# A change to a kernel

A Trainium2 kernel in raw Bass. Each change is traced through the code before it is run; then its result is given, and at the end why.

## The inputs

The reference program's inputs, by name, type and shape:

~~~text
x: float32 [8, 512, 256]
ctx_1024: float32 [8, 512, 256]
L0_xattn_Wq: float32 [256, 256]
L0_xattn_bq: float32 [256]
L0_xattn_Wk: float32 [256, 256]
L0_xattn_bk: float32 [256]
L0_xattn_Wv: float32 [256, 256]
L0_xattn_bv: float32 [256]
L0_xattn_Wo: float32 [256, 256]
L0_xattn_bo: float32 [256]
L0_ffn_W1: float32 [8, 1024, 256]
L0_ffn_b1: float32 [8, 1024]
L0_ffn_W2: float32 [8, 256, 1024]
L0_ffn_b2: float32 [8, 256]
~~~

## The kernel

This version passes the check below. Parts that the changes do not touch are left out, as marked.

~~~python
from contextlib import ExitStack
import concourse.bass as bass
from concourse import mybir
F32 = mybir.dt.float32
F32R = mybir.dt.float32r
ALU = mybir.AluOpType
ACT = mybir.ActivationFunctionType
AX = mybir.AxisListType
P = 128
B = 8
S = 512
D = 256
H = 16
HD = D // H
INTER = 1024
C = S // P
F = D // P
# ... lines 18 to 25 stand in the diff
HALF = 64
KN, KS = HALF - 1, HALF
PAIRS = H // 2
LAST = B - 1
B2_STEPS = 11
WQ, WK, WV, WO = range(4)
SPLITS = ((0, 0), (1, 0), (0, 1))
# ... lines 33 to 43 stand in the diff
QK_BANKS, WO_BANKS, V_BANKS = CHAIN_BANKS[:4], CHAIN_BANKS[4:6], CHAIN_BANKS[6:]
YT_BANKS = (1, 2)
Z_BANKS = (1, 2)
W21_BANKS = (0, 1)
MAXT_BANKS = (2, 1, 2, 0)
CHAIN_UNITS = ((2, 2, 3, 3, 4, 4), (5, 6, 7, 7, 7, 8), (10, 10, 11, 11, 11, 12), (14, 15, 15, 15, 15, 15), (18, 19, 19, 19, 19, 20), (21, 22, 22, 23, 24, 24), (27, 27, 27, 27, 28, 28), (29, 30, 30, 31, 31, 31), (34, 34, 35, 35, 36, 36))
# ... lines 50 to 56 stand in the diff
EVEN_AT = (19, 49)
MASK_AT = (29, 60)
HI_AT = (8, 13, 17, 20)
LO_AT = (9, 15, 19, 21)
W21_HI_AT = (2, 4)
B2_AT = 3
W21_LO_AT = (3, 4)
ATTN_AT = (51, 15)
# ... lines 65 to 81 stand in the diff
LAST_SUMS_BANK, LAST_INV_BANK = 3, 7
LAST_YT_BANKS = (4, 5)
LAST_Z_BANKS = (0, 1, 3, 7)
LAST_WARM_BANK = 3
def xattn_ffn(nc, x, xT, ctxT, wqT, bq, wkT, bk, wvT, bv, woT, bo, w1, b1, w2T, b2, out):
    with ExitStack() as stack:
        def sb(name, shape, dt=F32):
            return stack.enter_context(nc.sbuf_tensor(name, shape, dt))
        def pb(name):
            return stack.enter_context(nc.psum_tensor(name, [P, S], F32))
        def sem(name):
            return stack.enter_context(nc.semaphore(name))
        ident = sb("ident", [P, P])
        ones = sb("ones", [P, P])
        pick = sb("pick", [P, 4, 2])
# ... lines 97 to 105 left out
        x_in = sb("x_in", [P, C, D])
        ctx_hi = sb("ctx_hi", [P, F, S], F32R)
        ctx_lo = sb("ctx_lo", [P, F, S], F32R)
# ... lines 109 to 115 stand in the diff
        normedT_lo = sb("normedT_lo", [P, F, S], F32R)
        stats = [sb(f"stats{i}", [P, C, 6]) for i in range(2)]
        mean_var = [sb(f"mean_var{i}", [P, C, 2]) for i in range(2)]
        var_eps = [sb(f"var_eps{i}", [P, C]) for i in range(2)]
        norm_in = [sb(f"norm_in{i}", [P, 2, C]) for i in range(2)]
        rstd = [norm_in[i][:, 0, :] for i in range(2)]
        shift = [norm_in[i][:, 1, :] for i in range(2)]
        hi = sb("hi", [P, 2, 2, S], F32R)
        lo = sb("lo", [P, 2, 2, S], F32R)
        qs = sb("qs", [P, PAIRS, S], F32R)
        ks = sb("ks", [P, PAIRS, S], F32R)
        v_nat = sb("v_nat", [P, C, D])
# ... lines 128 to 134 stand in the diff
        odd_sum = sb("odd_sum", [P, S])
        sums = sb("sums", [P, 32])
        inv_small = sb("inv_small", [P, 32])
        inv_sum = sb("inv_sum", [P, S])
        attnT_hi = sb("attnT_hi", [P, 2, S], F32R)
        attnT_lo = sb("attnT_lo", [P, 2, S], F32R)
# ... lines 141 to 146 left out
        b2_all = [sb(f"b2_all{i}", [P, D]) for i in range(2)]
        w21_hi = [sb(f"w21_hi{i}", [P, F, D], F32R) for i in range(2)]
# ... lines 149 to 154 stand in the diff
        pv_bank = pb("pv")
        misc = [pb("misc0"), pb("misc1"), pb("misc2")]
        misc += st_bank + nat_bank + [pv_bank]
# ... lines 158 to 163 stand in the diff
        stacked = [sem(f"stacked{g}") for g in range(QUADS)]
        max_rows = sem("max_rows")
# ... lines 166 to 172 left out
        dve_set = sem("dve_set")
# ... lines 174 to 176 left out
        pv_done = sem("pv_done")
        maxT_done = sem("maxT_done")
        xT_done = sem("xT_done")
# ... lines 180 to 183 left out
        xn_ready = sem("xn_ready")
# ... lines 185 to 187 left out
        qk_first = sem("qk_first")
        qk_done = sem("qk_done")
        v_done = sem("v_done")
# ... lines 191 to 198 left out
        yT_done = sem("yT_done")
        z_done = sem("z_done")
        w21_done = sem("w21_done")
        exp_done = sem("exp_done")
        xT_ready = sem("xT_ready")
        yT_ready = sem("yT_ready")
        hi_ready = sem("hi_ready")
        yT_hi = sem("yT_hi")
        ctx_hi_ready = sem("ctx_hi_ready")
# ... lines 208 to 214 left out
        b2_ready = sem("b2_ready")
        w21_ready = sem("w21_ready")
        max_done = sem("max_done")
        lo_ready = sem("lo_ready")
        max_ready = sem("max_ready")
        v_ready = sem("v_ready")
# ... lines 221 to 225 left out
        aggr_done = [sem("xaggr_done"), sem("yaggr_done")]
        root_step = [sem("xroot_step"), sem("yroot_step")]
        rstd_ready = [sem("xrstd_ready"), sem("yrstd_ready")]
        norm_ready = [sem("xnorm_ready"), sem("ynorm_ready")]
        v_stacked = sem("v_stacked")
        attn_ready = sem("attn_ready")
        ctx_ready = sem("ctx_ready")
# ... lines 233 to 249 left out
                  ((nc.sync, "sp"), (nc.vector, "dve"), (nc.gpsimd, "pool"), (nc.tensor, "pe"))}
# ... lines 251 to 254 left out
        def st_of(u, prep):
            return (st_bank + nat_bank)[u % 4] if not prep and u >= LAST_ST else st_bank[u % 2]
# ... lines 257 to 265 left out
        def wait(eng, s, value):
            if not (isinstance(value, int) and value <= 0):
                eng.wait_ge(s, value)
        def wait_apart(eng, s, value):
            wait(eng, s, value)
            if not isinstance(value, int):
                eng.sem_inc(passed[eng.engine], 1)
# ... lines 273 to 282 left out
        def _(sp):
            def load_x(b):
                wait_apart(sp, stat_done[0], 4 * b)
                sp.dma_start(x_in[:, :, :], x[b].rearrange("(p c) d -> p c d", c=C)).then_inc(x_loaded, 16)
# ... lines 287 to 289 left out
            def save_ln(b):
                wait_apart(sp, rstd_ready[0], b + 1)
                wait_apart(sp, ln_ready, 16 * (b - 1))
                sp.dma_start(ln_dram.rearrange("t (p c) -> p t c", c=C), norm_in[0][:, :, :]).then_inc(ln_saved, 16)
# ... lines 294 to 299 stand in the diff
                sp.dma_start(ctx_in[:, :, :], ctxT[b].rearrange("f p s -> p f s")).then_inc(ctx_loaded, 16)
            def load_y(b):
                wait_apart(sp, stored, 32 * b)
                sp.dma_start(y[:, :, :], x[b].rearrange("(c p) d -> p c d", p=P)).then_inc(y_loaded, 16)
            def load_ffn(b, half):
                if half == 0:
                    wait_apart(sp, w21_done, b)
                    wait_apart(sp, b2_part_ready, b)
                part = slice(4 * half, 4 * half + 4)
                sp.dma_start(w1_in[:, part, :],
                             w1[b].rearrange("(p o) d -> p o d", o=OC)[:, part, :]).then_inc(ffn_loaded, 16)
                sp.dma_start(w2_in[:, part, :],
                             w2T[b].rearrange("(p o) d -> p o d", o=OC)[:, part, :]).then_inc(ffn_loaded, 16)
            def load_bias(b):
                sp.dma_start(b1_in[:, :], b1[b].rearrange("(p o) -> p o", o=OC)).then_inc(ffn_loaded, 16)
                sp.dma_start(b2_in[:, :], b2[b].rearrange("(a d) -> a d", a=1)).then_inc(ffn_loaded, 16)
            def stack_keys(b, g, order=QK_ORDER):
                wait_apart(sp, st_done, UNITS * (b - 1) + 16 * g + 16)
                wait_apart(sp, lo_ready, 4 * b + order.index((1, g // 2)) + 1)
                spread_heads(ks, 1, g)
            def stack_queries(b, g, order=QK_ORDER):
                wait_apart(sp, st_done, UNITS * (b - 1) + 16 * g + 16)
                wait_apart(sp, lo_ready, 4 * b + order.index((0, g // 2)) + 1)
                spread_heads(qs, 0, g)
            def spread_slot(dst, which, g, slot):
                rows = slice(64 * (g % 2), 64 * (g % 2) + 64)
                src = (hi, lo)[SLOTS[slot][which]]
                sp.dma_start(dst[slot:P:4, 2 * g:2 * g + 2, :].bitcast(F32),
                             src[rows, which, g // 2, :].bitcast(F32)).then_inc(stacked[g], 16)
# ... lines 329 to 331 left out
            def store_max(b, g):
                wait_apart(sp, max_ready, 4 * b + g + 1)
                wait_apart(sp, st_done, UNITS * (b - 1) + 16 * g + 16)
                dst = qs[KN:P:HALF, 2 * g:2 * g + 2, :].bitcast(F32)
                sp.dma_start(dst.rearrange("a h (c t) -> a (h c) t", c=C),
                             max_hi[:, :].bitcast(F32)).then_inc(max_rows, 16)
# ... lines 338 to 362 left out
            def turn(b, odd, post, prep, load):
# ... lines 364 to 374 left out
                if load:
                    load_xT(b + 2)
                if prep:
                    stack_keys(b + 1, 0)
# ... lines 379 to 389 stand in the diff
                    stack_keys(b + 1, 1)
                    stack_queries(b + 1, 1)
                gather_sums(b, 0)
                if load:
                    load_ctx(b + 2)
# ... lines 395 to 400 stand in the diff
                if post:
                    store_out(b - 1, 0)
                    store_out(b - 1, 1)
                if prep:
                    store_max(b + 1, 0)
# ... lines 406 to 408 left out
            sp.dma_start(x_in[:, :, :], x[0].rearrange("(c p) d -> p c d", p=P)).then_inc(x_loaded, 16)
            load_ctx(0)
            load_w(WK, wkT, const_k)
            sp.dma_start(bqk[:, 1, :], bk).then_inc(const_k, 16)
            load_w(WQ, wqT, const_q)
            sp.dma_start(bq_in[:, :], bq).then_inc(const_q, 16)
            load_w(WV, wvT, const_in)
# ... lines 416 to 446 stand in the diff
            sp.wait_ge(stored, 32 * B)
        @block.tensor
        def _(pe):
            mm = nc.tensor.matmul
            def rows(t):
                return slice(HALF * t, HALF * t + HALF)
            def stay_warm(n, bank):
                for _ in range(n):
                    mm(misc[bank][:, 0:P], ones[:, :], ident[:, :], start=True, stop=True)
# ... lines 456 to 463 left out
            def st(b, u, prep):
# ... lines 465 to 469 left out
                wait(pe, exp_done, UNITS * b + u - (3 if not prep and u >= LAST_ST + 2 else 1))
                mm(st_of(u, prep)[:, :], ks[rows(jp), 2 * g + jj, kc * P:(kc + 1) * P], qs[rows(jp), 2 * g + jj, :],
                   start=True, stop=True).then_inc(st_done, 1)
            def pv(b, n):
                g, kc = n // 4, n % 4
# ... lines 475 to 479 left out
                    else:
                        wait(pe, odd_copied, pair)
# ... lines 482 to 488 stand in the diff
                for n, (i, j) in enumerate(SPLITS):
                    last = mm(dst, left[i], right[j], start=start and n == 0, stop=stop and n == 2)
                return last
            def halves(pair, *index):
                return [t[index] for t in pair]
            ALL = slice(None)
            def transposeT(bank, f):
                for c in range(C):
                    last = nc.tensor.transpose(misc[bank][:, c * P:(c + 1) * P],
# ... lines 498 to 504 stand in the diff
                                   halves(src, ALL, f, ALL), start=(f == 0), stop=(f == F - 1))
                last.then_inc(qk_first, 1)
            def first_v(c, bank):
                for f in range(F):
                    last = product(misc[bank][:, (c % 2) * D:(c % 2 + 1) * D],
                                   halves((ctx_hi, ctx_lo), ALL, f, slice(c * P, (c + 1) * P)),
                                   halves((w_hi, w_lo), ALL, WV, f, ALL), start=(f == 0), stop=(f == F - 1))
                return last
# ... lines 513 to 550 left out
            def link_begin(b, k, post, prep):
                if prep:
                    if k == 0:
                        wait(pe, ctx_ready, b + 2)
# ... lines 555 to 562 stand in the diff
                        wait(pe, lo_ready, 4 * (b + 1) + k - 2)
                    if k == 6:
                        wait(pe, lo_ready, 4 * (b + 1) + 4)
                        wait(pe, max_ready, 4 * b + 3)
                if post:
                    if k == 4:
                        wait(pe, attn_ready, 2 * b - 1)
                        wait(pe, w21_ready, b + 1)
                        if prep:
                            wait(pe, b2_ready, b + 1)
                    if k == 5:
# ... lines 574 to 579 stand in the diff
                    wait(pe, qk_half, 4 * b + i + 1)
# ... lines 581 to 596 left out
            def z_step(b, odd, n):
# ... lines 598 to 600 left out
                for k in range(3):
                    for t in range(2):
                        half = t ^ phase
# ... lines 604 to 623 left out
            def w21_step(b, n, with_b2):
# ... lines 625 to 638 left out
            def w21_begin(b, post):
                wait(pe, ffn_loaded, 96 * (b + 2))
                wait(pe, max_ready, 4 * b + 4)
                wait(pe, lo_ready, 4 * (b + 1) + 3)
# ... lines 643 to 648 stand in the diff
                        w21_step(b, n, prep)
# ... lines 650 to 662 stand in the diff
                            if prep:
                                wait(pe, lo_ready, 4 * (b + 1) + 4)
                            wait_apart(pe, max_done, UNITS * b + 48)
                        maxT_half(b, 2, t)
                for n, at in enumerate(YT_UNITS):
                    if post and at == u:
                        if n == 0:
                            wait(pe, y_ready, 2 * b)
                            wait(pe, max_ready, 4 * b + 3)
                            if prep:
                                wait(pe, v_ready, 2 * (b + 1) + 1)
                            wait_apart(pe, norm_ready[1], 4 * b)
# ... lines 675 to 695 left out
                for t, at in enumerate(MAXT_UNITS[0]):
                    if prep and at == u:
                        if t == 0:
                            wait(pe, v_ready, 2 * (b + 1) + 1)
# ... lines 700 to 703 left out
            def turn(b, odd, post, prep, load):
                for u in range(UNITS):
# ... lines 706 to 708 left out
                    for n, at in enumerate(PV_UNITS):
                        if post and at == UNITS + u:
                            pv(b - 1, n)
                    for n, at in enumerate(PV_UNITS):
# ... lines 713 to 751 stand in the diff
            for n, at in enumerate(PV_UNITS):
                if at >= UNITS:
                    pv(LAST, n)
            pe.wait_ge(last_comb, 1)
            pe.wait_ge(exp_done, UNITS * B)
# ... lines 757 to 760 left out
            pe.wait_ge(attn_ready, 2 * LAST + 1)
            pe.wait_ge(max_done, UNITS * B)
            pe.wait_ge(out_ready, 2 * LAST)
# ... lines 764 to 783 left out
            for f in range(F):
                transposeT(LAST_YT_BANKS[f], f).then_inc(yT_done, 1)
            stay_warm(6, 6)
            for c in range(C):
                for f in range(F):
                    if c == 0:
                        pe.wait_ge(yT_ready, 2 * LAST + f + 1)
# ... lines 791 to 793 left out
        def _(act):
            def exp(b, u, prep):
# ... lines 796 to 803 stand in the diff
            def yT_copy(b, f):
                wait(act, yT_done, b + 1)
# ... lines 806 to 812 stand in the diff
            def hi_half(b, i):
                which, m = QK_ORDER[i]
# ... lines 815 to 817 left out
                act.activation(hi[:, which, m, :], misc[QK_BANKS[i]][:, :], ACT.Identity,
                               bias=bqk[:, which, m:m + 1]).then_inc(hi_ready, 1)
            def even_quad(b, pair):
                n = 2 * b + pair
                wait(act, pv_done, 16 * b + 8 * pair + 4)
                wait(act, sums_in, 32 * n)
                act.activation(even_sum[:, :], pv_bank[:, :], ACT.Copy).then_inc(even_out, 1)
            def mask_even(b, pair):
# ... lines 826 to 828 left out
                act.activation(even_ctx[:, :], even_sum[:, :], ACT.Copy,
                               scale=half_lo[:, 0:1]).then_inc(even_masked, 1)
# ... lines 831 to 836 left out
            def normalise(which, src, c0, c1):
                for c in range(c0, c1):
                    act.activation(normed[:, c, :], src[:, c, :], ACT.Identity, bias=shift[which][:, c:c + 1],
                                   scale=rstd[which][:, c:c + 1]).then_inc(norm_ready[which], 1)
            def b2_copy(b, odd):
                wait(act, w21_done, b + 1)
                wait(act, yb_ready, b - 1)
                act.activation(b2_all[odd][:, :], misc[W21_BANKS[0]][:, D:2 * D], ACT.Copy).then_inc(b2_ready, 1)
            def w21_copy(b, odd, f):
                wait(act, w21_done, b + 1)
                wait(act, z_done, b - 1)
                act.activation(w21_hi[odd][:, f, :], misc[W21_BANKS[f]][:, 0:D], ACT.Copy).then_inc(w21_hi_ready, 1)
            def ctx_split(b):
# ... lines 850 to 859 stand in the diff
                wait(act, divided, n + 1)
                wait(act, wo_done, 2 * b)
                act.activation(attnT_hi[:, pair, :], pair_ctx[:, :], ACT.Copy).then_inc(attn_hi_ready, 1)
            def turn(b, odd, post, prep, load):
                for u in range(UNITS):
# ... lines 865 to 876 stand in the diff
                        if prep and at == u:
                            hi_half(b + 1, i)
                    for pair, at in enumerate(EVEN_AT):
# ... lines 880 to 884 left out
                    if not prep and u == 57:
                        wait(act, sums_in, 32 * (2 * b + 1))
                        wait(act, odd_out, 2 * b + 1)
                        act.activation(odd_sum[:, :], even_sum[:, :], ACT.Copy,
                                       scale=half_hi[:, 0:1]).then_inc(last_even, 1)
                    if u == ODD_AT[0]:
                        odd_quad(b, 0)
                    for c, at in enumerate(NORM_AT):
# ... lines 893 to 903 stand in the diff
                        x_split(b + 2)
                    if load and u == CTX_SPLIT_AT:
# ... lines 906 to 935 stand in the diff
            act.wait_ge(rstd_ready[1], B)
            normalise(1, y, 3, C)
            act.wait_ge(z_done, LAST)
            for f in range(F):
                act.wait_ge(yT_done, LAST + f + 1)
                act.activation(normedT_hi[:, f, :], misc[LAST_YT_BANKS[f]][:, :], ACT.Copy).then_inc(yT_hi, 1)
        @block.vector
        def _(dve):
# ... lines 944 to 956 left out
            def statistics(which, src, c0, c1):
                for c in range(c0, c1):
                    dve.bn_stats(stats[which][:, c, :], src[:, c, :]).then_inc(stat_done[which], 1)
            def aggregate(which, b):
                wait(dve, stat_done[which], 4 * b + 4)
                wait_apart(dve, rstd_ready[which], b)
                for c in range(C):
                    dve.bn_aggr(mean_var[which][:, c, :], stats[which][:, c, :]).then_inc(aggr_done[which], 1)
            def lo_part(b, i, order, bank):
                which, m = order[i]
                wait(dve, hi_ready, 4 * b + i + 1)
                dve.scalar_tensor_tensor(lo[:, which, m, :], misc[bank][:, :], bqk[:, which, m:m + 1],
                                         hi[:, which, m, :].bitcast(F32), ALU.add,
                                         ALU.subtract).then_inc(lo_ready, 1)
            def rest(dst, src, hi_part, done):
                dve.tensor_tensor(dst, src, hi_part.bitcast(F32), ALU.subtract).then_inc(done, 1)
# ... lines 973 to 979 left out
            def w21_rest(b, odd, f, with_b2):
# ... lines 981 to 988 left out
            def w_rest(w):
                wait(dve, w_hi_ready, (WK, WQ, WV, WO).index(w) + 1)
                dve.scalar_tensor_tensor(w_lo[:, w], w_in[:, w], SCALE if w == WQ else 1.0,
                                         w_hi[:, w].bitcast(F32), ALU.mult, ALU.subtract).then_inc(w_ready, 1)
            def v_copy(b, half, bank):
                wait(dve, v_done, 2 * b + half + 1)
                wait(dve, v_stacked, 4 * b)
                dve.tensor_tensor(v_nat[:, 2 * half:2 * half + 2, :],
                                  misc[bank][:, :].rearrange("p (c d) -> p c d", c=2), bv_all[:, :, :].to_broadcast([P, 2, D]),
                                  ALU.add).then_inc(v_ready, 1)
# ... lines 999 to 1025 left out
            def turn(b, odd, post, prep, load):
                for u in range(UNITS):
                    for row, n in nats_of(b, u, post, prep):
                        row_max(row, n)
                    for c, at in enumerate(STATS_AT):
                        if load and at == u:
                            if c == 0:
                                wait(dve, x_loaded, 16 * (b + 3))
                                wait(dve, aggr_done[0], 4 * (b + 2))
                            statistics(0, x_in, c, c + 1)
                    if load and u == AGGR_AT[0]:
                        aggregate(0, b + 2)
                    if post:
                        if u == JOIN_AT[1]:
                            join(b - 1, 1)
# ... lines 1041 to 1048 stand in the diff
                        if prep and at == u:
                            lo_part(b + 1, i, QK_ORDER, QK_BANKS[i])
                    if u == MAX_AT[2]:
                        max_halves(b, 2)
                    for half, at in enumerate(Y_AT):
# ... lines 1054 to 1069 left out
                    for half, at in enumerate(OUT_AT):
                        if post and at == u:
# ... lines 1072 to 1080 stand in the diff
            dve.tensor_reduce(half_hi[:, :], halves[:, 1], AX.XY, ALU.add).then_inc(dve_set, 1)
# ... lines 1082 to 1113 stand in the diff
            dve.scalar_tensor_tensor(odd_sum[:, :], pv_bank[:, :], half_lo[:, 0:1], odd_sum[:, :],
                                     ALU.mult, ALU.add).then_inc(last_comb, 1)
            dve.wait_ge(even_masked, 2 * B)
            dve.wait_ge(attn_ready, 2 * LAST + 1)
            dve.scalar_tensor_tensor(pair_ctx[:, :], pv_bank[:, :], half_hi[:, 0:1], even_ctx[:, :],
                                     ALU.mult, ALU.add).then_inc(odd_out, 1)
            dve.wait_ge(last_sums, 1)
            dve.wait_ge(inv_saved, 32 * (2 * LAST + 1))
            dve.reciprocal(inv_small[:, :], misc[LAST_SUMS_BANK][:, 0:32]).then_inc(recip_ready, 1)
            dve.wait_ge(recip_ready, 2 * B)
            dve.tensor_copy(even_sum[:, :].rearrange("p (k i) -> p k i", i=HD),
                            inv_small[:, :].unsqueeze(2).to_broadcast([P, 32, HD])).then_inc(last_recip, 1)
            dve.wait_ge(last_inv, 1)
            dve.wait_ge(odd_out, 2 * B)
            dve.wait_ge(wo_done, 2 * LAST)
            dve.tensor_tensor(pair_ctx[:, :], pair_ctx[:, :], misc[LAST_INV_BANK][:, :],
                              ALU.mult).then_inc(divided, 1)
# ... lines 1131 to 1133 left out
            dve.wait_ge(aggr_done[1], 4 * LAST)
# ... lines 1135 to 1138 left out
                dve.wait_ge(last_y, c + 1)
                dve.bn_stats(stats[1][:, c, :], y[:, c, :]).then_inc(stat_done[1], 1)
# ... lines 1141 to 1146 stand in the diff
            for f in range(F):
                yT_rest(LAST, f, LAST_YT_BANKS[f])
            for c in range(C):
# ... lines 1150 to 1154 left out
        def _(pool):
            def inverse_root(which, b):
                wait(pool, aggr_done[which], 4 * b + 4)
                if which:
                    wait_apart(pool, norm_ready[1], 4 * b)
# ... lines 1160 to 1173 left out
            def v_stack(b, g):
                wait(pool, v_ready, 2 * b + 2)
                wait_apart(pool, pv_done, 16 * (b - 1) + 4 * g + 4)
                at = 16 * (g % 2)
                pool.tensor_copy(vs[:, :, 4 * g:4 * g + 4, at:at + 16],
                                 v_nat[:, :, 64 * g:64 * g + 64].rearrange("p c (h d) -> p c h d", h=4))\
                    .then_inc(v_stacked, 1)
# ... lines 1181 to 1190 left out
            def ctx_rest(b):
                wait(pool, ctx_hi_ready, b + 1)
                pool.tensor_tensor(ctx_lo[:, :, :], ctx_in[:, :, :], ctx_hi[:, :, :].bitcast(F32),
                                   ALU.subtract).then_inc(ctx_ready, 1)
            def x_norm(b):
                wait(pool, xT_loaded, 16 * b)
                wait(pool, ln_ready, 16 * b)
                pool.tensor_tensor(xT_in[:, :, :], xT_in[:, :, :], ln_bc[:, 0:1, :].to_broadcast([P, F, S]),
                                   ALU.mult).then_inc(xn_step, 1)
                wait(pool, xn_step, b)
                pool.tensor_tensor(xT_in[:, :, :], xT_in[:, :, :], ln_bc[:, 1:2, :].to_broadcast([P, F, S]),
                                   ALU.add).then_inc(xn_ready, 1)
            def x_rest(b):
                wait(pool, xT_hi_ready, b)
                pool.tensor_tensor(xT_lo[:, :, :], xT_in[:, :, :], xT_hi[:, :, :].bitcast(F32),
                                   ALU.subtract).then_inc(xT_ready, 1)
# ... lines 1207 to 1217 left out
            def b2_parts(b):
# ... lines 1219 to 1237 left out
            def turn(b, odd, post, prep, load):
                if post:
                    v_stack(b, 3)
                    divide(b - 1, 1)
# ... lines 1242 to 1251 stand in the diff
                    v_stack(b + 1, 0)
                    v_stack(b + 1, 1)
# ... lines 1254 to 1263 stand in the diff
            pool.wait_ge(pool_set, 1)
            pool.affine_select(out=ident[:, :], in_=ident[:, :], compare_op=ALU.not_equal, fill=1.0, base=0,
                               pattern=[[-1, P]], channel_multiplier=1).then_inc(pool_set, 1)
            pool.wait_ge(pool_set, 3)
            pool.memset(qs[:, :, :].bitcast(F32), 0.0).then_inc(rows_set, 1)
# ... lines 1269 to 1283 stand in the diff
def kernel(**inputs):
    import numpy as np
# ... lines 1286 to 1317 left out
~~~

## The check

Each version is built for the chip and then run in the instruction-level simulator with its race detector on. The run must end, and the outputs must be finite and agree with the reference within bounds. A version can fail by a data race, a semaphore race, a deadlock, NaN or inf, wrong values, a read of memory that it has not written, or a refusal by the build. The simulator fills memory that was never written with NaN and refuses most reads of bytes that still belong to an earlier tile.

## Change 1, to the kernel above

~~~diff
--- before.py
+++ after.py
@@ -18,8 +18,9 @@
 OC = INTER // P
 QUADS = H // 4
 UNITS = QUADS * 16
-LEAD = 28
-FIRST_LEAD = 26
+LEAD = 24
+FIRST_LEAD = 21
+PROBS = 4
 EPS = 1e-5
 SCALE = float(HD) ** -0.5
 SLOTS = ((0, 0), (1, 0), (0, 1))
@@ -33,11 +34,10 @@
 ST_HEADS = ((0, 0), (0, 1), (1, 0), (1, 1))
 NAT_HEADS = ((0, 1), (0, 0), (1, 1), (1, 0))
 STACKS = 2 * len(SLOTS) * 16
-FIRST_ORDER = ((1, 0), (1, 1), (0, 0), (0, 1))
 QK_ORDER = ((1, 0), (0, 0), (1, 1), (0, 1))
-FIRST_BANKS = (0, 1, 5, 6)
+FIRST_BANKS = (0, 1, 3, 4)
 FIRST_XT_BANKS = (3, 4)
-FIRST_V_BANKS = (2, 7)
+FIRST_V_BANKS = (0, 7)
 CHAIN = (("qk", 0), ("qk", 1), ("qk", 2), ("qk", 3), ("wo", 0), ("wo", 1), ("v", 0), ("v", 1))
 LINKS = len(CHAIN)
 CHAIN_BANKS = (2, 0, 1, 2, 0, 1, 2, 0)
@@ -50,7 +50,7 @@
 YT_UNITS = (36, 36, 36, 36, 38, 38, 39, 39)
 Z_UNITS = (43, 43, 43, 43, 47, 47, 47, 48)
 W21_UNITS = (51, 51, 52, 52, 52, 53, 55, 55, 59, 59, 60, 63, 63, 63, 63, 66)
-MAXT_UNITS = ((54, 55), (6, 7), (23, 24), (39, 40))
+MAXT_UNITS = ((57, 58), (9, 10), (25, 26), (41, 42))
 PV_UNITS = tuple(4 * n + 5 for n in range(16))
 ODD_AT = (35, 1)
 JOIN_AT = (37, 2)
@@ -65,17 +65,23 @@
 NORM_AT = (33, 33, 34, 34)
 YT_HI_AT = (39, 40)
 YT_LO_AT = (40, 41)
-X_SPLIT_AT = 47
-FIRST_X_SPLIT_AT = 1
+X_SPLIT_AT = 60
+FIRST_X_SPLIT_AT = 3
 CTX_SPLIT_AT = 45
 STATS_AT = (13, 13, 14, 14)
 AGGR_AT = (15, 29)
 INVERT_AT = (43, 7)
-MAX_AT = (57, 9, 24, 43)
+MAX_AT = (59, 11, 27, 44)
 Y_AT = (25, 28)
 V_AT = (33, 36)
 OUT_AT = (49, 53)
-FIRST_W21_AT = (3, 4, 5, 6, 7, 8, 9, 10, 11, 12, 13, 14, 15, 16, 19, 20)
+FIRST_W21_UNITS = (20, 20, 21, 21, 21, 22, 22, 23, 23, 23, 24, 24, 25, 25, 26, 26)
+FIRST_W21_HI_AT = (27, 28)
+FIRST_B2_AT = 27
+FIRST_W21_LO_AT = (28, 28)
+FIRST_CTX_SPLIT_AT = 0
+FIRST_V_AT = (2, 4)
+FIRST_WARM = 6
 FIRST_MAXT_BANK = 3
 LAST_ST = 44
 LAST_WO_BANKS = (4, 5, 6, 2)
@@ -109,7 +115,6 @@
         ctx_in = sb("ctx_in", [P, F, S])
         normed = sb("normed", [P, C, D])
         xT_in = sb("xT_in", [P, F, S])
-        ln_bc = sb("ln_bc", [P, 2, S])
         xT_hi = sb("xT_hi", [P, F, S], F32R)
         xT_lo = sb("xT_lo", [P, F, S], F32R)
         normedT_hi = sb("normedT_hi", [P, F, S], F32R)
@@ -128,7 +133,7 @@
         vs = sb("vs", [P, C, H, 32])
         neg_max = sb("neg_max", [P, 2, P])
         max_hi = sb("max_hi", [16, P], F32R)
-        probs = [sb(f"probs{i}", [P, 4, S]) for i in range(2)]
+        probs = [sb(f"probs{i}", [P, 4, S]) for i in range(PROBS)]
         even_ctx = sb("even_ctx", [P, S])
         even_sum = sb("even_sum", [P, S])
         pair_ctx = sb("pair_ctx", [P, S])
@@ -149,6 +154,7 @@
         w21_lo = [sb(f"w21_lo{i}", [P, F, D], F32R) for i in range(2)]
         inv_dram = nc.dram_tensor("inv_dram", (4, 2, S), F32, kind="Internal").ap()
         ln_dram = nc.dram_tensor("ln_dram", (2, S), F32, kind="Internal").ap()
+        ln_bc = normed[:, :, :].rearrange("p (t c) d -> p t (c d)", t=2)
         w_in = probs[0][:, :, :].rearrange("p w (f d) -> p w f d", f=F)
         st_bank = [pb("st0"), pb("st1")]
         nat_bank = [pb("nat0"), pb("nat1")]
@@ -158,6 +164,7 @@
         const_k = sem("const_k")
         const_q = sem("const_q")
         const_in = sem("const_in")
+        ks_set = sem("ks_set")
         x_loaded = sem("x_loaded")
         ctx_loaded = sem("ctx_loaded")
         ffn_loaded = sem("ffn_loaded")
@@ -294,6 +301,10 @@
             def spread_ln(b):
                 wait_apart(sp, ln_saved, 16 * b)
                 wait_apart(sp, xn_ready, b - 1)
+                if isinstance(b, int) and b == 1:
+                    wait(sp, xT_done, 2)
+                else:
+                    wait_apart(sp, yT_done, b - 2)
                 sp.dma_start(ln_bc[:, :, :], ln_dram.unsqueeze(0).to_broadcast([P, 2, S])).then_inc(ln_ready, 16)
             def load_ctx(b):
                 wait_apart(sp, ctx_ready, b)
@@ -379,11 +390,13 @@
                     stack_queries(b + 1, 0)
                 if load:
                     save_ln(b + 2)
-                    spread_ln(b + 2)
+                if not post:
+                    load_ffn(0, 0)
+                    load_ffn(0, 1)
+                    load_bias(0)
+                store_max(b, 2)
                 if prep:
                     load_ffn(b + 1, 0)
-                store_max(b, 2)
-                if prep:
                     load_ffn(b + 1, 1)
                     load_bias(b + 1)
                 if prep:
@@ -395,6 +408,8 @@
                 save_inverse(b, 0)
                 store_max(b, 3)
                 spread_inverse(b, 0)
+                if load:
+                    spread_ln(b + 2)
                 if prep:
                     stack_keys(b + 1, 2)
                     stack_queries(b + 1, 2)
@@ -416,31 +431,32 @@
             sp.dma_start(bv_all[:, 0, :], bv.partition_broadcast(P)).then_inc(const_in, 16)
             sp.dma_start(bo_all[:, :], bo.partition_broadcast(P)).then_inc(const_in, 16)
             load_w(WO, woT, const_in)
-            load_ffn(0, 0)
-            load_ffn(0, 1)
-            load_bias(0)
             load_xT(1)
-            sp.wait_ge(dve_set, 3)
+            sp.wait_ge(dve_set, 1)
+            sp.wait_ge(ks_set, 1)
             sp.dma_start(ks[KN:P:HALF, :, :].bitcast(F32), ones[0:64, :]).then_inc(ones_in, 16)
             sp.wait_ge(norm_ready[0], 4)
             load_x(1)
             sp.wait_ge(rows_set, 1)
-            for g in range(QUADS):
-                if g == 3:
-                    load_ctx(1)
-                    store_max(0, 0)
-                stack_keys(0, g, FIRST_ORDER)
-                if g == 0:
-                    sp.wait_ge(hi_ready, FIRST_ORDER.index((0, 0)) + 1)
-                    spread_slot(qs, 0, g, 0)
-                    spread_slot(qs, 0, g, 2)
-                    sp.wait_ge(lo_ready, FIRST_ORDER.index((0, 0)) + 1)
-                    spread_slot(qs, 0, g, 1)
-                else:
-                    stack_queries(0, g, FIRST_ORDER)
-                if g == 1:
-                    save_ln(1)
-                    spread_ln(1)
+            sp.wait_ge(hi_ready, QK_ORDER.index((1, 0)) + 1)
+            spread_slot(ks, 1, 0, 0)
+            spread_slot(ks, 1, 0, 1)
+            sp.wait_ge(lo_ready, QK_ORDER.index((1, 0)) + 1)
+            spread_slot(ks, 1, 0, 2)
+            sp.wait_ge(hi_ready, QK_ORDER.index((0, 0)) + 1)
+            spread_slot(qs, 0, 0, 0)
+            spread_slot(qs, 0, 0, 2)
+            sp.wait_ge(lo_ready, QK_ORDER.index((0, 0)) + 1)
+            spread_slot(qs, 0, 0, 1)
+            stack_keys(0, 1)
+            stack_queries(0, 1)
+            save_ln(1)
+            spread_ln(1)
+            load_ctx(1)
+            store_max(0, 0)
+            for g in (2, 3):
+                stack_keys(0, g)
+                stack_queries(0, g)
             turns(sp, turn)
             store_out(LAST, 0)
             store_out(LAST, 1)
@@ -482,7 +498,7 @@
                 wait(pe, exp_done, UNITS * b + 4 * n + 4)
                 for j in range(4):
                     last = mm(pv_bank[32 * j:32 * j + 32, :], vs[:, kc, 4 * g + j, :],
-                              probs[n % 2][:, j, :], start=(kc == 0), stop=(kc == 3),
+                              probs[n % PROBS][:, j, :], start=(kc == 0), stop=(kc == 3),
                               tile_position=(0, 32 * j), skip_group_check=True)
                 last.then_inc(pv_done, 1)
             def product(dst, left, right, start=True, stop=True):
@@ -498,7 +514,7 @@
                                                normed[:, c, f * P:(f + 1) * P], ident[:, :])
                 return last
             def first_qk(i, bank):
-                which, m = FIRST_ORDER[i]
+                which, m = QK_ORDER[i]
                 src, w = ((xT_hi, xT_lo), WQ) if which == 0 else ((ctx_hi, ctx_lo), WK)
                 for f in range(F):
                     last = product(misc[bank][:, :], halves((w_hi, w_lo), ALL, w, f, slice(m * P, (m + 1) * P)),
@@ -555,8 +571,9 @@
                         wait(pe, max_ready, 4 * b + 1)
                     if k == 1:
                         wait(pe, xT_ready, b + 1)
-                        wait(pe, w21_ready, b + 1)
-                        wait(pe, b2_ready, b + 1)
+                        if post:
+                            wait(pe, w21_ready, b + 1)
+                            wait(pe, b2_ready, b + 1)
                     if k == 2:
                         wait(pe, max_ready, 4 * b + 2)
                     if k in (3, 4, 5):
@@ -574,6 +591,9 @@
                         wait(pe, max_ready, 4 * b + 2)
                     if k == 7:
                         wait(pe, y_ready, 2 * b - 1)
+                elif k == 7:
+                    wait(pe, w21_ready, 1)
+                    wait(pe, b2_ready, 1)
             def link_swap(b, k, post, prep):
                 kind, i = CHAIN[k]
                 if kind == "qk" and prep:
@@ -643,6 +663,10 @@
                 wait(pe, v_ready, 2 * (b + 1) + 2)
                 if post:
                     wait(pe, out_ready, 2 * b - 1)
+            def first_w21_begin():
+                wait(pe, ffn_loaded, 96)
+                wait(pe, max_ready, 2)
+                wait(pe, lo_ready, 4 + 3)
             def jobs(b, odd, u, post, prep, load):
                 for n, at in enumerate(W21_UNITS):
                     if post and at == UNITS + u:
@@ -650,13 +674,19 @@
                 for t, at in enumerate(MAXT_UNITS[1]):
                     if at == u:
                         if t == 0:
-                            wait(pe, w21_ready, b + 1)
+                            if post:
+                                wait(pe, w21_ready, b + 1)
                             wait_apart(pe, max_done, UNITS * b + 32)
                         maxT_half(b, 1, t)
                 for k in range(LINKS + 1):
                     for n, at in enumerate(CHAIN_UNITS[k]):
                         if at == u:
                             chain_step(b, k, n, post, prep)
+                for n, at in enumerate(FIRST_W21_UNITS):
+                    if not post and at == u:
+                        if n == 0:
+                            first_w21_begin()
+                        w21_step(0, n, True)
                 for t, at in enumerate(MAXT_UNITS[2]):
                     if at == u:
                         if t == 0:
@@ -713,39 +743,45 @@
                         if at == u:
                             pv(b, n)
                     jobs(b, odd, u, post, prep, load)
+                    if not post and u < PV_UNITS[0]:
+                        stay_warm(1, 7)
             pe.wait_ge(pool_set, 3)
-            pe.wait_ge(dve_set, 2)
+            pe.wait_ge(dve_set, 1)
             stay_warm(24, 7)
+            pe.wait_ge(norm_ready[0], 4)
+            for f in range(F):
+                transposeT(FIRST_XT_BANKS[f], f).then_inc(xT_done, 1)
             pe.wait_ge(ctx_ready, 1)
             pe.wait_ge(w_ready, 1)
             first_qk(0, FIRST_BANKS[0])
-            pe.wait_ge(norm_ready[0], 4)
-            for f in range(F):
-                transposeT(FIRST_XT_BANKS[f], f).then_inc(xT_done, 1)
-            first_qk(1, FIRST_BANKS[1])
             pe.wait_ge(first_xT, 2)
             pe.wait_ge(w_ready, 2)
-            for i in (2, 3):
+            for i in (1, 2, 3):
                 first_qk(i, FIRST_BANKS[i])
+            pe.wait_ge(lo_ready, 1)
             pe.wait_ge(w_ready, 3)
-            for c in range(C):
-                last = first_v(c, FIRST_V_BANKS[c // 2])
-                if c % 2:
-                    last.then_inc(v_done, 1)
-            pe.wait_ge(lo_ready, 4)
-            pe.wait_ge(dve_set, 6)
-            pe.wait_ge(v_ready, 2)
+            for c in range(2):
+                last = first_v(c, FIRST_V_BANKS[0])
+            last.then_inc(v_done, 1)
+            pe.wait_ge(lo_ready, 2)
+            pe.wait_ge(ks_set, 1)
             for n in range(FIRST_LEAD):
                 nat(0, n, first_nat_of(n))
-                for k, at in enumerate(FIRST_W21_AT):
-                    if at == n:
-                        if k == 0:
-                            pe.wait_ge(ffn_loaded, 96)
-                        w21_step(0, k, True)
+                if n in FIRST_V_AT:
+                    last = first_v(2 + FIRST_V_AT.index(n), FIRST_V_BANKS[1])
+                    if n == FIRST_V_AT[1]:
+                        last.then_inc(v_done, 1)
+                else:
+                    stay_warm(2, 1)
                 if n == 17:
                     wait(pe, max_done, 16)
+                    pe.wait_ge(lo_ready, 3)
+                    pe.wait_ge(dve_set, 6)
                     nc.tensor.transpose(misc[FIRST_MAXT_BANK][:, 0:P], neg_max[:, 0, :],
                                         ident[:, :]).then_inc(maxT_done, 1)
+            stay_warm(FIRST_WARM, 1)
+            pe.wait_ge(v_ready, 2)
+            pe.wait_ge(lo_ready, 4)
             pe.wait_ge(rows_set, 2)
             pe.wait_ge(ones_in, 16)
             turns(pe, turn)
@@ -796,8 +832,8 @@
                 kc, j = u // 4, u % 4
                 wait(act, st_done, UNITS * b + u + 1)
                 if j == 0:
-                    wait(act, pv_done, 16 * b + kc - 1)
-                act.activation(probs[kc % 2][:, j, :], st_of(u, prep)[:, :], ACT.Exp).then_inc(exp_done, 1)
+                    wait(act, pv_done, 16 * b + kc - (PROBS - 1))
+                act.activation(probs[kc % PROBS][:, j, :], st_of(u, prep)[:, :], ACT.Exp).then_inc(exp_done, 1)
             def first_xT_copy(f):
                 act.wait_ge(xT_done, f + 1)
                 act.activation(xT_hi[:, f, :], misc[FIRST_XT_BANKS[f]][:, :], ACT.Copy).then_inc(first_xT_hi, 1)
@@ -806,7 +842,7 @@
                 wait(act, z_done, b)
                 act.activation(normedT_hi[:, f, :], misc[YT_BANKS[f]][:, :], ACT.Copy).then_inc(yT_hi, 1)
             def first_hi_half(i):
-                which, m = FIRST_ORDER[i]
+                which, m = QK_ORDER[i]
                 act.wait_ge(qk_first, i + 1)
                 act.activation(hi[:, which, m, :], misc[FIRST_BANKS[i]][:, :], ACT.Identity,
                                bias=bqk[:, which, m:m + 1]).then_inc(hi_ready, 1)
@@ -850,10 +886,14 @@
                 wait(act, ctx_loaded, 16 * (b + 1))
                 wait(act, v_done, 2 * b)
                 wait(act, qk_done, 4 * (b - 1))
+                if isinstance(b, int) and b == 1:
+                    wait(act, qk_first, 4)
                 act.activation(ctx_hi[:, :, :], ctx_in[:, :, :], ACT.Copy).then_inc(ctx_hi_ready, 1)
             def x_split(b):
                 wait(act, xn_ready, b)
                 wait(act, qk_done, 4 * (b - 1))
+                if isinstance(b, int) and b == 1:
+                    wait(act, qk_first, 4)
                 act.activation(xT_hi[:, :, :], xT_in[:, :, :], ACT.Copy).then_inc(xT_hi_ready, 1)
             def attn_split(b, pair):
                 n = 2 * b + pair
@@ -865,12 +905,16 @@
                     exp(b, u, prep)
                     if post and u == ODD_AT[1]:
                         odd_quad(b - 1, 1)
-                    if u == W21_HI_AT[0]:
-                        w21_copy(b, odd, 0)
-                    if prep and u == B2_AT:
+                    for f, at in enumerate(W21_HI_AT):
+                        if post and at == u:
+                            w21_copy(b, odd, f)
+                    if post and prep and u == B2_AT:
                         b2_copy(b, odd)
-                    if u == W21_HI_AT[1]:
-                        w21_copy(b, odd, 1)
+                    for f, at in enumerate(FIRST_W21_HI_AT):
+                        if not post and at == u:
+                            w21_copy(0, 0, f)
+                    if not post and u == FIRST_B2_AT:
+                        b2_copy(0, 0)
                     if post and u == ATTN_AT[1]:
                         attn_split(b - 1, 1)
                     for i, at in enumerate(HI_AT):
@@ -893,11 +937,14 @@
                         if post and at == u:
                             if c == 0:
                                 wait(act, yT_done, b - 1)
+                                wait(act, xn_ready, b + 1 if prep else LAST)
                                 wait(act, rstd_ready[1], b)
                             normalise(1, y, c, c + 1)
                     for f, at in enumerate(YT_HI_AT):
                         if post and at == u:
                             yT_copy(b - 1, f)
+                    if not post and u == FIRST_CTX_SPLIT_AT:
+                        ctx_split(1)
                     if not post and u == FIRST_X_SPLIT_AT:
                         x_split(1)
                     if load and u == X_SPLIT_AT:
@@ -906,30 +953,33 @@
                         ctx_split(b + 2)
                     if u == ATTN_AT[0]:
                         attn_split(b, 0)
-            act.wait_ge(dve_set, 2)
+            act.wait_ge(dve_set, 1)
             act.activation(even_ctx[:, 0:P], ones[:, :], ACT.Exp)
+            for half in range(2):
+                part = slice(half * PAIRS // 2, (half + 1) * PAIRS // 2)
+                last = act.activation(ks[:, part, :], ones[:, 0:1].unsqueeze(2).to_broadcast([P, PAIRS // 2, S]), ACT.Copy,
+                                      scale=0.0)
+            last.then_inc(ks_set, 1)
             ctx_split(0)
             act.wait_ge(const_k, CONSTS_QK)
             act.activation(w_hi[:, WK], w_in[:, WK], ACT.Copy).then_inc(w_hi_ready, 1)
+            act.wait_ge(rstd_ready[0], 1)
+            normalise(0, x_in, 0, 2)
             act.wait_ge(const_q, CONSTS_QK)
             act.activation(w_hi[:, WQ], w_in[:, WQ], ACT.Copy, scale=SCALE).then_inc(w_hi_ready, 1)
             act.activation(bqk[:, 0, :], bq_in[:, :], ACT.Copy, scale=SCALE).then_inc(act_set, 1)
-            act.wait_ge(rstd_ready[0], 1)
-            normalise(0, x_in, 0, C)
+            for f in range(F):
+                first_xT_copy(f)
             act.wait_ge(act_set, 1)
             first_hi_half(0)
-            for f in range(F):
-                first_xT_copy(f)
             first_hi_half(1)
-            first_hi_half(2)
             act.wait_ge(const_in, CONSTS)
             act.activation(w_hi[:, WV], w_in[:, WV], ACT.Copy).then_inc(w_hi_ready, 1)
+            first_hi_half(2)
             act.activation(w_hi[:, WO], w_in[:, WO], ACT.Copy).then_inc(w_hi_ready, 1)
             first_hi_half(3)
-            act.wait_ge(dve_set, 5)
+            act.wait_ge(dve_set, 4)
             act.wait_ge(w_ready, 4)
-            act.wait_ge(qk_first, 4)
-            ctx_split(1)
             turns(act, turn)
             attn_split(LAST, 1)
             act.wait_ge(yT_done, LAST)
@@ -1041,8 +1091,11 @@
                         if u == INVERT_AT[1]:
                             invert(b - 1, 1)
                     for f, at in enumerate(W21_LO_AT):
-                        if at == u:
+                        if post and at == u:
                             w21_rest(b, odd, f, prep)
+                    for f, at in enumerate(FIRST_W21_LO_AT):
+                        if not post and at == u:
+                            w21_rest(0, 0, f, True)
                     if u == MAX_AT[1]:
                         max_halves(b, 1)
                     for i, at in enumerate(LO_AT):
@@ -1072,9 +1125,8 @@
                             out_half(b - 1, half, Z_BANKS[half])
                     if u == MAX_AT[0] and prep:
                         max_halves(b + 1, 0)
+            dve.memset(ones[:, :], 1.0).then_inc(dve_set, 1)
             dve.memset(neg_max[:, :, :], 0.0).then_inc(dve_set, 1)
-            dve.memset(ones[:, :], 1.0).then_inc(dve_set, 1)
-            dve.memset(ks[:, :, :].bitcast(F32), 0.0).then_inc(dve_set, 1)
             dve.wait_ge(pool_set, 3)
             halves = ident[:, :].rearrange("p (j h d) -> p h j d", j=4, h=2)
             dve.tensor_reduce(half_lo[:, :], halves[:, 0], AX.XY, ALU.add).then_inc(dve_set, 1)
@@ -1082,32 +1134,39 @@
             dve.wait_ge(x_loaded, 16)
             statistics(0, x_in, 0, C)
             aggregate(0, 0)
-            dve.tensor_copy(pick[:, :, 0], halves[:, 1, :, 0])
+            dve.wait_ge(aggr_done[0], 4)
+            dve.wait_ge(root_step[0], 2)
+            for c in range(2, C):
+                dve.tensor_scalar(normed[:, c, :], x_in[:, c, :], mean_var[0][:, c, 0:1], rstd[0][:, c:c + 1],
+                                  ALU.subtract, ALU.mult).then_inc(norm_ready[0], 1)
+            w_rest(WK)
+            dve.tensor_copy(pick[:, :, 0], halves[:, 1, :, 0]).then_inc(dve_set, 1)
             dve.tensor_copy(pick[:, :, 1], halves[:, 0, :, 0]).then_inc(dve_set, 1)
-            w_rest(WK)
-            dve.wait_ge(ctx_hi_ready, 1)
-            rest(ctx_lo[:, :, :], ctx_in[:, :, :], ctx_hi[:, :, :], ctx_ready)
             w_rest(WQ)
             dve.wait_ge(act_set, 1)
-            lo_part(0, 0, FIRST_ORDER, FIRST_BANKS[0])
             for f in range(F):
                 first_xT_rest(f)
-            lo_part(0, 1, FIRST_ORDER, FIRST_BANKS[1])
-            lo_part(0, 2, FIRST_ORDER, FIRST_BANKS[2])
+            lo_part(0, 0, QK_ORDER, FIRST_BANKS[0])
+            lo_part(0, 1, QK_ORDER, FIRST_BANKS[1])
             w_rest(WV)
-            lo_part(0, 3, FIRST_ORDER, FIRST_BANKS[3])
-            w_rest(WO)
-            for half in range(2):
-                v_copy(0, half, FIRST_V_BANKS[half])
+            lo_part(0, 2, QK_ORDER, FIRST_BANKS[2])
+            lo_part(0, 3, QK_ORDER, FIRST_BANKS[3])
             dve.wait_ge(x_loaded, 32)
             dve.wait_ge(aggr_done[0], 4)
-            statistics(0, x_in, 0, C)
-            aggregate(0, 1)
             for n in range(FIRST_LEAD):
                 row_max(0, n, first_nat_of(n))
+                if n < C:
+                    statistics(0, x_in, n, n + 1)
+                if n == C:
+                    aggregate(0, 1)
+                if n == 5:
+                    v_copy(0, 0, FIRST_V_BANKS[0])
+                if n == 7:
+                    v_copy(0, 1, FIRST_V_BANKS[1])
                 if n == 18:
                     dve.wait_ge(maxT_done, 1)
                     dve.tensor_copy(max_hi[:, :], misc[FIRST_MAXT_BANK][0:16, 0:P]).then_inc(max_ready, 1)
+            w_rest(WO)
             turns(dve, turn)
             dve.wait_ge(pv_done, 16 * B)
             dve.wait_ge(last_even, 1)
@@ -1141,6 +1200,7 @@
             aggregate(1, LAST)
             dve.wait_ge(root_step[1], 3 * LAST + 2)
             dve.wait_ge(yT_done, LAST)
+            dve.wait_ge(xn_ready, LAST)
             for c in range(3):
                 dve.tensor_scalar(normed[:, c, :], y[:, c, :], mean_var[1][:, c, 0:1], rstd[1][:, c:c + 1],
                                   ALU.subtract, ALU.mult).then_inc(last_norm, 1)
@@ -1242,10 +1302,11 @@
                     attn_rest(b - 1, 1)
                 if load:
                     inverse_root(0, b + 2)
-                    x_norm(b + 2)
                 if post:
                     inverse_root(1, b - 1)
                     add_b2(b - 1, 1 - odd)
+                if not post:
+                    b2_parts(0)
                 if prep:
                     b2_parts(b + 1)
                 if prep:
@@ -1254,10 +1315,12 @@
                 divide(b, 0)
                 attn_rest(b, 0)
                 if load:
-                    x_rest(b + 2)
+                    x_norm(b + 2)
                     ctx_rest(b + 2)
                 if prep:
                     v_stack(b + 1, 2)
+                if load:
+                    x_rest(b + 2)
                 add_bo(b)
             pool.memset(ident[:, :], 0.0).then_inc(pool_set, 1)
             pool.memset(neg_half[:, :], -0.5).then_inc(pool_set, 1)
@@ -1269,15 +1332,17 @@
             pool.wait_ge(rows_set, 1)
             inverse_root(0, 0)
             pool.wait_ge(rstd_ready[0], 1)
+            ctx_rest(0)
             pool.memset(vs[:, :, :, :], 1.0).then_inc(rows_set, 1)
             pool.wait_ge(rows_set, 2)
-            b2_parts(0)
+            inverse_root(0, 1)
             pool.wait_ge(const_in, CONSTS)
-            for g in range(QUADS):
-                v_stack(0, g)
-            inverse_root(0, 1)
+            v_stack(0, 0)
+            v_stack(0, 1)
+            x_norm(1)
+            v_stack(0, 2)
+            v_stack(0, 3)
             ctx_rest(1)
-            x_norm(1)
             x_rest(1)
             turns(pool, turn)
             inverse_root(1, LAST)
~~~

### Trace

1. The diff, hunk by hunk.
 - Constants: LEAD 28→24, FIRST_LEAD 26→21, PROBS=4; FIRST_ORDER removed; FIRST_BANKS (0,1,3,4); FIRST_V_BANKS (0,7); MAXT, MAX and X_SPLIT units moved; FIRST_W21 tables added.
 - Buffers: `ln_bc` becomes a view of `normed`; `probs` has four buffers; semaphore `ks_set` is new.
 - SP: `spread_ln` waits on xT_done or yT_done and moves later; `load_ffn(0)` moves into turn 0; the prologue uses QK_ORDER.
 - PE: xT transposes come first; first_v is split around nat; the w21 work of batch 0 moves into turn 0.
 - ACT: `ks` is zeroed by ACT; normalise covers chunks 0-1; `ctx_split(1)` moves into turn 0; waits on xn_ready are added.
 - DVE: memsets are reordered; normalise covers chunks 2-3; ctx_lo moves to Pool; v_copy and statistics are interleaved with row_max.
 - Pool: ctx_rest(0), b2_parts(0) and x_norm move.

2. Space. `probs` grows by two buffers of 4*512*4 = 8192 bytes, so +16384 bytes per partition. `ln_bc` frees 2*512*4 = 4096 bytes. Net growth is 12288 bytes. Several allocations are left out, so the total cannot be formed here.

3. The view `normed[:, :, :].rearrange("p (t c) d -> p t (c d)", t=2)`: normed is [128,4,256], so t=2, c=2, and (c d)=512 is contiguous. The shape [128,2,512] matches the old `ln_bc`. `ln_bc[:, 0:1, :]` is 512 wide, as x_norm expects.

4. Can `ln_bc` and `normed` overlap in time? For batch 1, normed is last read by the first transposes; `wait(sp, xT_done, 2)` closes that. For b+2 = 2 in turn 0, `yT_done` needs value 0, which is trivial, since y(0) is normalised only in turn 1, and ACT there waits `xn_ready, b + 1`: turn 1 waits for xn_ready 2, and x_norm(2) runs in Pool's turn 0. In a runtime turn b, normalise(1, y) for batch b-1 writes normed at units 33-34 after xn_ready b+1; yT_done reaches b after the transposes; spread_ln(b+2) waits yT_done ≥ b. That matches one use of each, alternately. At the last turn, `LAST` = 7 = the number of x_norms (batches 1 to 7). The final DVE write waits `xn_ready, LAST` too, and the ACT normalise(1, y, 3, C) writes chunk 3 after rstd_ready[1]; xn_ready 7 has long since been awaited on ACT.

5. Does this create a cycle? In turn b, SP reaches spread_ln(b+2) after spread_inverse(b, 0). It waits yT_done ≥ b, set by PE about unit 39 of turn b. That transposition needs normed, gated on xn_ready b+1, from turn b-1. SP items after it are stack_keys(b+1, 2), gated by other things. Pool's x_norm(b+2) now follows attn_rest(b, 0), itself after divide(b, 0), which needs spread_inverse(b, 0), ahead on SP. ACT x_split moved to unit 60 and needs xn_ready. Pool x_norm of 1024 columns twice fits before that or merely delays; no reverse edge appears, since x_norm waits only on ln_ready. xT_hi is next read by PE in turn b+1. No cycle.

6. Is ctx_rest(b+2) behind x_norm on Pool a problem? CTX_SPLIT_AT is 45, earlier than X_SPLIT_AT 60 on ACT, so ctx_hi_ready precedes it. x_rest waits xT_hi_ready from unit 60; v_stack(b+1, 2) precedes it and waits v_ready and pv_done of the batch, `16*(b)+12` by printed formula: pv n=11 at unit 49 of turn b. No wait points back at x_rest.

7. Turn 0 SP. After removal of the prologue load_ffn(0), turn 0 issues `load_ffn(0,0); load_ffn(0,1); load_bias(0)`, all with trivial waits, then `store_max(b, 2)`, then load_ffn(1, 0) waiting w21_done ≥ 1 and b2_part_ready ≥ 1. w21(0) runs at units 20-26 after `ffn_loaded 96`. Six transfers of 16 make 96. b2_parts(0) runs in Pool's turn 0 before b2_parts(1). In SP order, store_max(0, 2) waits max_ready 3, from MAX_AT[2]=27. MAXT_UNITS[2] is 25-26, after W21. The old order put load_ffn before store_max; the new order gives load_ffn(1) after it. PE at first_w21_begin waits max_ready 2 and lo_ready 7.

8. lo_ready 7 at unit 20 of turn 0: prologue gives 4; the QK chain for batch 1 gives LO_AT (9, 15, 19, 21), so three by unit 19. This matches, and banks W21_BANKS (0,1): QK_BANKS = (2,0,1,2). Bank 0 was QK link 1, bank 1 link 2; both read by lo 6 and 7. Bank 2 is link 3, CHAIN_UNITS index 3 at units 14-15. Does bank 0 or 1 see another link between units 20 and 28? CHAIN links 4 and 5 (wo, banks 0, 1) at units 18-24 are post-only work; in turn 0 there is no post. Links 6 (v, bank 2), units 27-28 by index 6, and 7 (v, bank 0), units 29-31. MAXT 2 uses bank MAXT_BANKS[2] = 2 at 25-26.

9. Bank 0 at link 7: `elif k == 7: wait(pe, w21_ready, 1); wait(pe, b2_ready, 1)`. The `elif` pairs with `if post:`, so it covers turn 0. w21_ready 1 comes after w21_rest on DVE at units 28, which waits w21_hi_ready from ACT units 27 and 28; b2_copy(0, 0) at ACT 27. In w21_copy the waits are `w21_done, b+1` and `z_done, -1`. These come before link 7's v work. Bank 2 at link 6 after maxT 2: link_begin's lines there are partly printed: `if k == 6: wait lo_ready 8; wait max_ready 4b+3` closes it, with max_ready 3 at DVE unit 27.

10. DVE order against that: at unit 27 max_halves(0, 2) needs maxT_done from PE 26; unit 28 W21_LO. In ACT, exp(27) waits st_done u+1 = 28, and w21_copy waits w21_done. PE issues W21 at u=26 before st(27)'s successors, with st(28) waiting exp_done 27. Consistent. W21_HI at u=2 and 4 for post turns is unchanged in effect; bank 0 link 1 in post turns still waits w21_ready.

11. Does maxT 1 in turn 0, bank MAXT_BANKS[1]=1 at units 9-10, collide with qk link 2 (units 10-11)? `k == 2: wait max_ready 4b+2` with MAX_AT[1]=11 closes it. Bank 1 also held `stay_warm` and first_qk(1), both earlier on PE; lo_part(0, 1) read bank 1, covered by `lo_ready 2` before nat, then stay_warm(2,1) writes after. ACT read is hi, before lo.

12. Prologue banks. misc order: 0,1,2 = misc; 3,4 = st; 5,6 = nat; 7 = pv. FIRST_BANKS (0,1,3,4): banks 3, 4 held xT transposes; `pe.wait_ge(first_xT, 2)` precedes first_qk(2) and (3); first_xT is DVE's final xT read, after ACT's hi. Nat uses banks 5, 6 and 2 at lead time, via `first_nat_of`. But QK banks 3,4 are st banks: st(0) in the turn follows `lo_ready 4`. FIRST_MAXT_BANK 3 at n=17: `lo_ready 3` frees bank 3. st(0) on bank 3 must follow max_ready of max 0; does PE wait? In the passing code bank 3 was also FIRST_MAXT_BANK, and st's operands need max_rows, which store_max gates on max_ready 1. Closed if st waits max_rows; those lines are left out.

13. first_v chunk pair 0 on bank 0: needs `lo_ready 1` (bank 0 freed) and w_ready 3. Chunks 2,3 on bank 7 within nat at n=2, 4; stay_warm(24, 7) precedes on PE. v_copy at DVE n=5 waits v_done 1 and n=7 v_done 2. Then turn 0 `stay_warm(1, 7)` for u<5 writes bank 7; v_copy's read is closed by `v_ready 2`. pv(0,0) at unit 5 starts after. The link on bank 0 follows v_ready.

14. w_ready numbering. DVE order is WK, WQ, WV, then WO after the row_max loop. ACT waits `w_ready, 4` before turns because probs[0] aliases w_in: exp(0) overwrites probs[0]. w_in is [4 x 512], only probs[0]. Pass. Does w_rest(WO) wait w_hi_ready 4? ACT: WK, WQ, WV, first_hi_half(2), WO. In order. Could DVE's row_max hold w_rest behind something on ACT? row_max needs nat, which needs stacks; ACT needs w_ready only at the end. No cycle.

15. dve_set count: ones 1, neg_max 2, half_lo 3, half_hi 4, pick0 5, pick1 6. ACT `dve_set 4` gives half_lo, half_hi. PE and SP `dve_set 1` mean ones. In-order completion on DVE is strict FIFO per the Trainium skill. neg_max is written by row_max, transposed after dve_set 6.

16. `ks` zeroing by ACT: Copy of ones[:,0:1] with step-0 broadcast, scale 0.0, finite result. It writes F32R; `last.then_inc(ks_set, 1)` rides the second half, ACT FIFO. `ks[KN:P:HALF]` DMA waits ks_set. Stack keys after also on SP: `ks_set` first, closed. nat reads ks? PE waits ks_set.
 `part = slice(half * PAIRS // 2, ...)`: 0:4 and 4:8.

17. norm_ready[0] now comes from ACT 2 and DVE 2, waited at 4, the full total, so any order is sound for that wait. Later increments: none in x batches. Is DVE's rstd input ordered? `dve.wait_ge(root_step[0], 2)` versus ACT's `rstd_ready[0] 1`. root_step increments lie in the omitted inverse_root; the last part's DVE uses `root_step[1], 3 * LAST + 2`, so step 2 of three per batch is rstd. Consistent with it. Step 3 makes shift.
 x_loaded(1) waits norm_ready 4, so x_in is not overwritten early. `load_x`'s wait stat_done 4 also holds.

18. Statistics for batch 1 interleave: x_loaded 32 then stats[0] overwrites, after aggr_done 4. mean_var[0] is read by DVE normalise earlier; aggregate(0,1) waits rstd_ready[0] 1. Fine. Pool inverse_root(0,1) now precedes v_stack and waits aggr_done 8, from DVE after n=4. DVE n=5 v_copy waits `v_stacked, 0`. row_max n needs nat only. SP save_ln(1) waits rstd_ready 2 while sitting before stack_keys(0, 2). Nat n up to 4 needs stacked group 0 and possibly more; groups 0 and 1 are stacked beforehand. So aggregate is reached provided first five nats need only g≤1. FIRST_LEAD nats per group are 16, so n=0..15 is group 0.

19. Then store_max(0,0) precedes stack_keys(0, 2): needs max_ready 1, from DVE n=18, PE n=17. nat 17..20 is group 1, stacked earlier. spread_ln(1), load_ctx(1) precede store_max: load_ctx(1) waits ctx_ready 1, Pool ctx_rest(0). That Pool step follows rstd_ready wait, and needs ctx_hi_ready 1 from ACT; early ACT. spread_ln waits ln_saved 16, xn_ready 0. No cycle. Groups 2, 3 stack later; st in turn 0 and nat at lead 24: in turn 0, nats start group 2 (n=32) near u = 8. Turn 0 DVE row_max waits follow.

20. ctx_split(1) at u=0 of turn 0 on ACT overwrites ctx_hi; it waits `v_done 2`, ctx_loaded 32, `qk_first 4`, and also ctx_rest(0)'s read of ctx_hi must be over: ctx_in loading waits ctx_ready 1. Good. Pool ctx_rest(1) writes ctx_lo: read by first_v; ctx_hi_ready 2 follows v_done 2. ctx_rest(1) precedes x_rest(1) on Pool; x_split(1) at u=3 waits xn_ready 1. x_norm(1) waits xT_loaded 16 and ln_ready 16, sitting between v_stack groups. v_stack(0,2) waits v_ready 2. Not cyclic; pv(0,0) needs v_stacked.

21. xT_in and ln_bc (normed) for x_norm(1): xT_done 2 awaited. x_rest(1) writes xT_lo, read by first_qk; xT_hi_ready follows `qk_first 4`. Good. qk_first increments on f loops for four; all on PE in order.

22. probs with four buffers: exp j==0 waits `pv_done 16b + kc - 3`; kc runs u//4 to 15, with buffer kc % 4 whose previous user is n-4, pv_done 16b+kc-3 counts pv 0..kc-4. Exact. Across batches 16%4=0 keeps parity. PV lags: pv at unit 4n+5. pv reads probs[n % PROBS]. One hazard: pv(b-1, 15) in turn b at u=1 uses probs[3], next written at u=12. exp waits close it.

23. stack semaphore sharing: in the prologue each `spread_slot` adds 16 to its group's semaphore; totals per group remain 6*16 = 96 = STACKS. stack_keys also carried an st_done wait, at most 0 in batch 0. Pool b2_parts(0) in turn 0 then b2_parts(1): `load_ffn(1)` waits b2_part_ready 1 so w2_in is safe. b2_parts(0) sits before Pool's divide(0,0); it waits ffn_loaded from SP turn 0, whose predecessors include stack_keys(1,0), stack_queries(1,0), save_ln(2), which need lo_ready 5, 6 and rstd_ready[0] 3. inverse_root(0, 2) precedes b2_parts on Pool, needing aggregate at DVE unit 15. Then ffn arrives; Pool b2_parts(1) needs ffn_loaded 192, behind SP store_max(0,2) at max 27 and w21_done 1. w21 step with b2 needs b2_part_ready 1, from Pool. v_stack(1,0) after b2_parts(1), none backwards. stack_keys(1,0) waits st_done 16, at unit 15. PE W21 at 20 waits for ffn to load, a stall, not a cycle: ACT and DVE stall behind it.

24. Does W21 waiting ffn_loaded 96 close on anything SP issues after store_max? No. save_ln(2) waits ln_ready 16. Closed. The riskiest access is the `ln_bc` alias of `normed`, held by `wait(act, xn_ready, ...)` and `wait_apart(sp, yT_done, b - 2)`. In unrolled or runtime turns, yT_done at PE increments once per batch: yT_copy waits `yT_done, b+1`, agreeing. The forecast is that the version passes; residual risk sits in space and left-out lines.

Verdict before the run: it passes the check (chance of passing: 70 in 100).

### Result

The version deadlocked.

~~~text
DeadlockException: Deadlock detected!
simulate(): machine quiescent with 9 timeline(s) still parked — deadlock:
  Core 0: PE waits for DVE, DVE waits for PE.
  The program has branches, so an instruction said to be still to come may never run.
  Core 0: PE is stuck at I-1207 (EventSemaphore, just before kernel.py:540): max_ready (Sem165) is 1 and must be >= 2. DVE I-7115 (TensorCopy, kernel.py:1006) would add 1, but comes 2 instructions after I-7112, where DVE is stuck; 22 more instructions would add to it.
  Core 0: DVE is stuck at I-7112 (TensorReduce, kernel.py:1001): nat_done (Sem122) is 35 and must be >= 36. PE I-1215 (Matmult, kernel.py:478) would add 1, but comes 6 instructions after I-1207, where PE is stuck; 348 more instructions would add to it.
  Core 0: ACT is stuck at I-5360 (Activation, kernel.py:836): st_done (Sem121) is 11 and must be >= 12. PE I-1213 (Matmult, kernel.py:487) would add 1, but comes 5 instructions after I-1207, where PE is stuck; 372 more instructions would add to it.
  Core 0: SP is stuck at I-116 (DMACopy, kernel.py:347): max_ready (Sem165) is 1 and must be >= 2. DVE I-7115 (TensorCopy, kernel.py:1006) would add 1, but comes 2 instructions after I-7112, where DVE is stuck; 22 more instructions would add to it.
  Core 0: PL is stuck at I-8791 (EventSemaphore, just before kernel.py:1223): xag
~~~

## Trying a fix

PE waits for `max_ready` 2 and holds 1. `st_done` 11 puts it in unit 10, where `CHAIN_UNITS[2]` starts and `link_begin` asks `max_ready, 4 * b + 2`. DVE would add that count in `max_halves(b, 1)`, but the change moved `MAX_AT[1]` from 9 to 11. DVE runs unit 11's `row_max` first, needing `nat_done` 36; with `LEAD` 24 the 35 nats issued are 24 + 11, through unit 10, and the next follows PE's wait. ACT's `st_done` 12 and SP's `max_ready` 2 are victims; the Pool line is cut. Step 11 took the wait as closed. If the copy is what moves, it must go no later than unit 10, after both `MAXT_UNITS[1]` halves. Moving `MAX_AT[1]` leaves the PE schedule alone. `MAX_AT[2]` and link 6 share unit 27, which is sound.

~~~diff
--- before.py
+++ after.py
@@ -72,5 +72,5 @@
 AGGR_AT = (15, 29)
 INVERT_AT = (43, 7)
-MAX_AT = (59, 11, 27, 44)
+MAX_AT = (59, 10, 27, 44)
 Y_AT = (25, 28)
 V_AT = (33, 36)
~~~

In unit 10 PE issues its scores and, in `jobs`, the second half of `maxT_half(b, 1, t)` before link 2. DVE's unit 10 then needs only issued work, so `max_ready` reaches 2. Row 31 falls in unit 7, so the maxima are complete. No count or space changes. The remaining risk is a fault hidden behind this one: the delayed `load_ffn(0, 0)`, the `ln_bc` alias, or waits in left-out lines. Chance of passing: 71 in 100.

The patched version passed the check.

The pass confirms that `MAX_AT[1]` = 10 cures the deadlock; the patched version was not run on a chip. It adds no order and gives up one unit of the later placement. "after both `MAXT_UNITS[1]` halves" is stronger than the run shows, since unit 9 was not tried. "24 + 11" is not how turn 0 issues its nats: the prologue issues `FIRST_LEAD` = 21, so the turn has issued 14 by unit 10. That sum and "Row 31 falls in unit 7" assume that turn 0 first catches up to `LEAD` = 24 and then keeps one nat per unit, in left-out lines: likely.

## Why change 1 failed

The deciding rule comes from the code: a PE wait in unit 10 cannot be met by DVE work that comes after a `row_max` on a nat which PE issues only in unit 11. `MAX_AT[1]` = 9 protected the unchanged wait before. A chip would hang too. The Trainium skill's PSUM and TensorE pages give VectorE a strict FIFO queue and let PE advance only LDWEIGHTS.

The trace in hindsight. Step 11 went wrong: "`k == 2: wait max_ready 4b+2` with MAX_AT[1]=11 closes it." It closed the bank 1 conflict by naming the wait, and assumed the wait could be met. The same step had link 2 at "units 10-11"; the table runs to unit 12, but the start is what counts. Unit 10 on PE waiting for unit 11 on DVE was already in view, and the DVE `turn` prints `row_max(row, n)` at the top of the unit.

Step 10 did compare units across engines, but only around units 26 to 28, where no wait stands a unit before its producer. Steps 5, 19, 23 and 24 looked for cycles through SP and Pool and did not test PE against DVE at unit 10.

Two smaller slips did not decide the result. Step 5 says that `x_norm` waits only on `ln_ready`; it also waits on `xT_loaded` and on its own `xn_step`. Step 7 puts `MAXT_UNITS[2]`, units 25 and 26, after W21, but `FIRST_W21_UNITS` also runs through unit 26, so the two overlap.

The exact nat count per unit is left out; the message supplies 35 against 36. The trace named no second fault, and the run of the patched version showed none.

To carry over. When a change shifts unit tables of engines that run in lockstep, compare for each wait the waiter's unit with the producer's unit. A wait placed a unit before its producer deadlocks if the producing engine first consumes something the waiter issues later.
